# Re-placing the second layer's output projection and key-maximum jobs in a hand-scheduled two-layer attention kernel

A Trainium2 kernel in raw Bass, reviewed for correctness before it was run.

## The reference

~~~python
import numpy as np
import jax
import jax.numpy as jnp
def _softmax(x, axis=-1):
    return jax.nn.softmax(x, axis=axis)
def _gelu(x):
    return jax.nn.gelu(x, approximate=True)
def _silu(x):
    return jax.nn.silu(x)
def _sigmoid(x):
    return jax.nn.sigmoid(x)
def _layernorm(x, axis=-1, eps=1e-5):
    m = jnp.mean(x, axis=axis, keepdims=True)
    v = jnp.var(x, axis=axis, keepdims=True)
    return (x - m) / jnp.sqrt(v + eps)
def _scatter_add(tgt, idx, src, axis=0):
    return tgt.at[idx].add(src)
def _segment_sum(src, seg, n):
    return jax.ops.segment_sum(src, seg, n)
kernel_name = 'mk_conv_seq_d2_conv_nchw256_95fe4f'
def setup_inputs(seed: int = 0):
    np.random.seed(seed)
    _w = jnp.asarray
    def _rec_inputs():
        import jax
        import jax.numpy as jnp
        _gk = jax.random.key(seed)
        x = -0.0002928 + 1 * jax.random.normal(jax.random.fold_in(_gk, 1), (4, 256, 64, 64), jnp.float32)
        return x
    x = _rec_inputs()
    def _L0_conv_setup():
        import jax, jax.numpy as jnp
        import numpy as np
        B, C, H, W = (4, 256, 64, 64)
        CQK = C // 8
        key = jax.random.key(seed)
        ks = jax.random.split(key, 4)
        scale = 0.02
        x = jax.random.normal(ks[0], (B, C, H, W), dtype=jnp.float32)
        Wq = jax.random.normal(ks[1], (CQK, C), dtype=jnp.float32) * scale
        bq = jnp.zeros((CQK,), dtype=jnp.float32)
        Wk = jax.random.normal(ks[2], (CQK, C), dtype=jnp.float32) * scale
        bk = jnp.zeros((CQK,), dtype=jnp.float32)
        Wv = jax.random.normal(ks[3], (C, C), dtype=jnp.float32) * scale
        bv = jnp.zeros((C,), dtype=jnp.float32)
        gamma = jnp.ones((1,), dtype=jnp.float32)
        return {'x': x, 'Wq': Wq, 'bq': bq, 'Wk': Wk, 'bk': bk, 'Wv': Wv, 'bv': bv, 'gamma': gamma}
    _L0_conv_all = _L0_conv_setup()
    _L0_conv_in = {k: v for k, v in _L0_conv_all.items() if k in ('Wq', 'bq', 'Wk', 'bk', 'Wv', 'bv', 'gamma', )}
    del _L0_conv_all
    def _L1_conv_setup():
        import jax, jax.numpy as jnp
        import numpy as np
        B, C, H, W = (8, 256, 64, 64)
        def conv1x1(x, w, b):
            return jnp.einsum('oc,nchw->nohw', w, x) + b[None, :, None, None]
        def maxpool2(x):
            return jax.lax.reduce_window(x, -jnp.inf, jax.lax.max, (1, 1, 2, 2), (1, 1, 2, 2), 'VALID')
        key = jax.random.key(seed)
        ks = jax.random.split(key, 10)
        d = C // 8
        dv = C // 2
        s = 0.05
        return {'x': jax.random.normal(ks[0], (B, C, H, W), jnp.float32), 'theta_w': jax.random.normal(ks[1], (d, C), jnp.float32) * s, 'theta_b': jax.random.normal(ks[2], (d,), jnp.float32) * s, 'phi_w': jax.random.normal(ks[3], (d, C), jnp.float32) * s, 'phi_b': jax.random.normal(ks[4], (d,), jnp.float32) * s, 'g_w': jax.random.normal(ks[5], (dv, C), jnp.float32) * s, 'g_b': jax.random.normal(ks[6], (dv,), jnp.float32) * s, 'out_w': jax.random.normal(ks[7], (C, dv), jnp.float32) * s, 'out_b': jax.random.normal(ks[8], (C,), jnp.float32) * s, 'gamma': jnp.array([0.3], jnp.float32)}
    _L1_conv_all = _L1_conv_setup()
    _L1_conv_in = {k: v for k, v in _L1_conv_all.items() if k in ('theta_w', 'theta_b', 'phi_w', 'phi_b', 'g_w', 'g_b', 'out_w', 'out_b', 'gamma', )}
    del _L1_conv_all
    return {
        "x": x,
        "L0_conv_Wq": _L0_conv_in["Wq"],
        "L0_conv_bq": _L0_conv_in["bq"],
        "L0_conv_Wk": _L0_conv_in["Wk"],
        "L0_conv_bk": _L0_conv_in["bk"],
        "L0_conv_Wv": _L0_conv_in["Wv"],
        "L0_conv_bv": _L0_conv_in["bv"],
        "L0_conv_gamma": _L0_conv_in["gamma"],
        "L1_conv_theta_w": _L1_conv_in["theta_w"],
        "L1_conv_theta_b": _L1_conv_in["theta_b"],
        "L1_conv_phi_w": _L1_conv_in["phi_w"],
        "L1_conv_phi_b": _L1_conv_in["phi_b"],
        "L1_conv_g_w": _L1_conv_in["g_w"],
        "L1_conv_g_b": _L1_conv_in["g_b"],
        "L1_conv_out_w": _L1_conv_in["out_w"],
        "L1_conv_out_b": _L1_conv_in["out_b"],
        "L1_conv_gamma": _L1_conv_in["gamma"],
    }
def reference(x, L0_conv_Wq, L0_conv_bq, L0_conv_Wk, L0_conv_bk, L0_conv_Wv, L0_conv_bv, L0_conv_gamma, L1_conv_theta_w, L1_conv_theta_b, L1_conv_phi_w, L1_conv_phi_b, L1_conv_g_w, L1_conv_g_b, L1_conv_out_w, L1_conv_out_b, L1_conv_gamma):
    import jax
    import jax.numpy as jnp
    def _L0_conv_ref(x, Wq, bq, Wk, bk, Wv, bv, gamma):
        import jax, jax.numpy as jnp
        import numpy as np
        B, C, H, W = (4, 256, 64, 64)
        CQK = C // 8
        b, c, h, w = x.shape
        n = h * w
        xf = x.reshape(b, c, n)
        q = jnp.einsum('oc,bcn->bon', Wq, xf) + bq[:, None]
        k = jnp.einsum('oc,bcn->bon', Wk, xf) + bk[:, None]
        v = jnp.einsum('oc,bcn->bon', Wv, xf) + bv[:, None]
        scores = jnp.einsum('bci,bcj->bij', q, k)
        attn = jax.nn.softmax(scores, axis=1)
        out = gamma * jnp.einsum('bcn,bnm->bcm', v, attn) + xf
        return out.reshape(b, c, h, w)
    def _L1_conv_ref(x, theta_w, theta_b, phi_w, phi_b, g_w, g_b, out_w, out_b, gamma):
        import jax, jax.numpy as jnp
        import numpy as np
        B, C, H, W = (8, 256, 64, 64)
        def conv1x1(x, w, b):
            return jnp.einsum('oc,nchw->nohw', w, x) + b[None, :, None, None]
        def maxpool2(x):
            return jax.lax.reduce_window(x, -jnp.inf, jax.lax.max, (1, 1, 2, 2), (1, 1, 2, 2), 'VALID')
        n, c, h, w = x.shape
        N, M = (h * w, h // 2 * (w // 2))
        theta = conv1x1(x, theta_w, theta_b).reshape(n, c // 8, N).transpose(0, 2, 1)
        phi = maxpool2(conv1x1(x, phi_w, phi_b)).reshape(n, c // 8, M)
        energy = jnp.einsum('nid,ndj->nij', theta, phi)
        attention = jax.nn.softmax(energy, axis=-1)
        g = maxpool2(conv1x1(x, g_w, g_b)).reshape(n, c // 2, M)
        out = jnp.einsum('ncj,nij->nci', g, attention)
        out = out.reshape(n, c // 2, h, w)
        out = conv1x1(out, out_w, out_b)
        return gamma * out + x
    def _gn(v, G=32, eps=1e-5):
        B_, C_, H_, W_ = v.shape
        g = v.reshape(B_, G, C_ // G, H_, W_)
        m = jnp.mean(g, axis=(2, 3, 4), keepdims=True)
        s = jnp.var(g, axis=(2, 3, 4), keepdims=True)
        return ((g - m) / jnp.sqrt(s + eps)).reshape(v.shape)
    def _ln_c(v, eps=1e-6):
        m = jnp.mean(v, axis=1, keepdims=True)
        s = jnp.var(v, axis=1, keepdims=True)
        return (v - m) / jnp.sqrt(s + eps)
    def _ln_t(v, eps=1e-5):
        m = jnp.mean(v, axis=-1, keepdims=True)
        s = jnp.var(v, axis=-1, keepdims=True)
        return (v - m) / jnp.sqrt(s + eps)
    def _to_tokens(v):
        B_, C_, H_, W_ = v.shape
        return v.reshape(B_, C_, H_ * W_).transpose(0, 2, 1)
    def _from_tokens(t, like):
        B_, C_, H_, W_ = like.shape
        return t.transpose(0, 2, 1).reshape(B_, C_, H_, W_)
    x = _L0_conv_ref(x, L0_conv_Wq, L0_conv_bq, L0_conv_Wk, L0_conv_bk, L0_conv_Wv, L0_conv_bv, L0_conv_gamma)
    x = _L1_conv_ref(x, L1_conv_theta_w, L1_conv_theta_b, L1_conv_phi_w, L1_conv_phi_b, L1_conv_g_w, L1_conv_g_b, L1_conv_out_w, L1_conv_out_b, L1_conv_gamma)
    return x
_drawn_inputs = setup_inputs
def setup_inputs(seed=0):
    import zlib
    import numpy as np
    out = dict(_drawn_inputs(seed))
    spreads = {'L0_conv_bq': (0.0, 0.8), 'L0_conv_bk': (0.0, 0.8), 'L0_conv_bv': (0.0, 0.1)}
    factors = {'L0_conv_Wq': 4.597,
     'L0_conv_Wk': 4.713,
     'L0_conv_Wv': 4.238,
     'L1_conv_theta_b': 8.0,
     'L1_conv_phi_b': 8.0,
     'L1_conv_g_b': 6.535,
     'L1_conv_out_b': 3.998}
    for name, (base, spread) in spreads.items():
        noise = np.random.default_rng([zlib.crc32(name.encode()), seed]).standard_normal(out[name].shape)
        drawn = base * np.exp(spread * noise) if base else spread * noise
        out[name] = jnp.asarray(drawn.astype(out[name].dtype))
    for name, factor in factors.items():
        out[name] = (out[name] * factor).astype(out[name].dtype)
    return out
~~~

## The kernel before

This version passed the check below.

Parts that the change does not touch are left out, as marked.

~~~python
from collections import namedtuple
from contextlib import ExitStack
import concourse.bass as bass
from concourse import mybir
B, C, N = 4, 256, 4096
P = 128
DK = C // 8
DV = C // 2
CT = C // P
R3 = 3 * DK
CH = 512
NCH = N // CH
SUBS = CH // P
IMG_W = 64
PW = IMG_W // 2
KT = (N // P, N // 4 // P)
KC = (N // CH, N // 4 // CH)
VT = (CT, 1)
WCOLS = 2 * P + C + DV
W_KQ, W_V, W_G = (0, P), 2 * P, 2 * P + C
COL_KQ, COL_BV, COL_BG, COL_BO, COL_G0, COL_G1 = (0, 1), 2, 4, 5, 7, 8
NCOLS = 9
RING, PRING = 4, 3
SRING = 2
AHEAD, SPLIT_AHEAD, SUM_AHEAD, SOFT = 3, 2, 2, 2
QSLOTS, KSLOTS = 16, KC[0] + 1
ASLOTS, PSLOTS = 3, 2
X0, X1, Y, S0, S1, X2, O0, A = range(8)
Job = namedtuple("Job", "name l b c k")
Entry = namedtuple("Entry", "place job")
def sequence():
    order = [(0, 0, n) for n in range(NCH)]
    for b in range(B - 1):
        order.append((0, b + 1, 0))
        order += [(1, b, n) for n in range(NCH)]
        order += [(0, b + 1, n) for n in range(1, NCH)]
    return order + [(1, B - 1, n) for n in range(NCH)]
SEQ = sequence()
TILE = [(*chunk, t) for chunk in SEQ for t in range(KT[chunk[0]])]
TILES = len(TILE)
START = {tile[:3]: g for g, tile in enumerate(TILE) if tile[3] == 0}
POSITION = {chunk: i for i, chunk in enumerate(SEQ)}
GATE = START[1, B - 1, 0]
def tile_no(l, b, n, t=0):
    return START[l, b, n] + t
def tile_at(g):
    return TILE[g]
def chunk_no(l, b, n):
    return POSITION[l, b, n]
def chunk_before(l, b, n):
    i = POSITION[l, b, n]
    return SEQ[i - 1] if i else None
def wide(l, b, n):
    return l == 0 and n < (NCH - 2 if b + 1 < B else NCH - 1) and not (n == 0 and b > 0)
WIDE_NO = {chunk: i for i, chunk in enumerate(c for c in SEQ if wide(*c))}
SECOND_BEFORE = {chunk: sum(c[0] for c in SEQ[:i]) for i, chunk in enumerate(SEQ)}
def output_bank(l, n):
    return l * n % 2
def summed_in_pairs(l, b, n):
    prev = chunk_before(l, b, n)
    return l == 0 and (prev is None or prev[0] == 0)
def own_x1(b, c):
    return not (c == 0 and b > 0)
X_ORDER = [(0, 0, c) for c in range(ASLOTS, NCH)]
for _b in range(1, B):
    X_ORDER += [(0, _b, c) for c in (0, 1, 2, 3, 4, 6, 5, 7)] + [(2, _b, 6), (1, _b, 0)]
X_USE = {use: i for i, use in enumerate(X_ORDER)}
def replaced(l, b, n):
    return l == 0 and n == 0 and b > 0
def begin_step(h, ahead):
    l, b, n, t = tile_at(h)
    if h >= GATE:
        return max(h - ahead, GATE)
    return max(h - ahead, START[l, b, n] - SOFT if replaced(l, b, n) else 0)
def begun_at(g, ahead):
    return [h for h in range(g, min(g + ahead + 1, TILES)) if begin_step(h, ahead) == g]
ROUNDS0 = ((0, 2, (9, 3), (10, 1), (10, 3)), (0, 3, (11, 1), (12, 1), (12, 3)), (0, 4, (15, 3), (16, 1), (16, 3)),
           (0, 6, (18, 3), (19, 1), (20, 1)), (0, 5, (21, 3), (22, 1), (22, 3)), (0, 7, (22, 3), (23, 1), (23, 3)),
           (2, 6, (26, 3), (27, 1), (27, 3)))
KEYS0 = ((0, (1, 1), X1, (2, 1)), (1, (3, 1), X1, (4, 1)), (2, (12, 1), X1, (13, 1)), (3, (14, 1), X1, (15, 1)),
         (4, (18, 1), X1, (19, 1)), (6, (21, 1), X1, (22, 1)), (5, (23, 3), X1, (24, 3)), (7, (25, 3), X1, (26, 3)))
VALUES0 = ((0, 0, (2, 3), X2, (3, 3)), (0, 1, (4, 3), X2, (5, 3)), (1, 0, (6, 3), X2, (7, 3)),
           (1, 1, (8, 3), X2, (9, 3)), (2, 0, (13, 3), X2, (14, 3)), (2, 1, (15, 1), X2, (16, 1)),
           (3, 0, (16, 3), X2, (17, 3)), (3, 1, (18, 1), X2, (19, 1)), (4, 0, (19, 3), X2, (20, 3)),
           (4, 1, (21, 1), X2, (22, 1)), (5, 0, (24, 3), X2, (25, 3)), (5, 1, (26, 1), X2, (27, 1)),
           (6, 0, (28, 3), X2, (29, 3)), (6, 1, (30, 1), X2, (31, 1)))
VALUES0_NEXT = ((7, 0, (1, 1), X2, (2, 1)), (7, 1, (2, 3), X2, (3, 3)))
MAXIMA0 = ((0, ((7, 3, X0), (8, 1, X0), (8, 3, X0), (9, 3, X0))), (1, ((10, 3, X0), (11, 3, X0), (12, 1, X0), (12, 3, X0))),
           (2, ((14, 1, X0), (14, 3, X0), (15, 1, X0), (15, 3, X0))), (3, ((16, 3, X0), (17, 3, X0), (18, 1, X0), (18, 3, X0))),
           (4, ((20, 3, X0), (21, 1, X0), (21, 3, X0), (22, 3, X0))), (6, ((23, 3, X0), (24, 2, X0), (24, 3, X0), (25, 2, X0))),
           (5, ((25, 3, X0), (26, 1, X0), (26, 3, X0), (27, 1, X1))), (7, ((27, 1, X0), (27, 3, X1), (27, 3, X0), (28, 2, X0))))
MAXIMA1 = ((0, 3, X0), (1, 3, X0), (2, 3, X0), (3, 1, X0), (3, 3, X0), (4, 3, X0), (5, 3, X0), (6, 3, X0))
def make_plan():
    before, during, bank = {}, {}, {}
    def on(job, at):
        bank[job] = at
        return job
    def maxima(l, b, n, kc, sub, at):
        return on(Job("ST", l, b, n, kc * SUBS + sub), at)
    def project0(b, c, banks):
        k, v0, v1 = banks
        return (on(Job("K0", 0, b, c, 0), k), Job("K0L", 0, b, c, 0),
                on(Job("V0", 0, b, c, 0), v0), Job("V0L", 0, b, c, 0),
                on(Job("V0", 0, b, c, 1), v1), Job("V0L", 0, b, c, 1))
    def rounding(l, b, c):
        return [Job("X", l, b, c, 0)] + [Job("XL", l, b, c, k) for k in range(CT)]
    def put(g, place, *jobs):
        for job in jobs:
            during.setdefault(g, []).append(Entry(place, job))
    turn = [X1, Y, S0, S1, X2]
    st_turn = [X0, O0, A]
    begin = [*rounding(0, 0, 0), *rounding(0, 0, 1)]
    for c in range(NCH):
        k, kl, v0, vl0, v1, vl1 = project0(0, c, [turn[(3 * c + i) % len(turn)] for i in range(3)])
        st = [maxima(0, 0, 0, c - 1, s, st_turn[(4 * c + s) % 3]) for s in range(SUBS)] if c else []
        begin += st[:2] + [k, v0, kl] + st[2:] + [vl0, v1, vl1]
        if c + 2 < NCH:
            begin += rounding(0, 0, c + 2)
    begin += [maxima(0, 0, 0, NCH - 1, s, (X0, O0, A, X1)[s]) for s in range(SUBS)]
    begin.append(Job("M", 0, 0, 0, 0))
    before[0] = begin
    def second_layer(g, b, c, x, xl, k1, k1k, k1m, g1, t1, t1l):
        put(g + x[0], x[1], Job("X", 1, b, c, 0))
        for k in range(CT):
            put(g + xl[k][0], xl[k][1], Job("XL", 1, b, c, k))
        put(g + k1[0], k1[1], on(Job("K1", 1, b, c, 0), X1))
        put(g + k1k[0], k1k[1], Job("K1K", 1, b, c, 0), Job("K1Q", 1, b, c, 0))
        put(g + k1m[0], k1m[1], Job("K1M", 1, b, c, 0), Job("K1L", 1, b, c, 0))
        put(g + g1[0], g1[1], on(Job("G1", 1, b, c, 0), g1[2]))
        put(g + t1[0], t1[1], on(Job("T1", 1, b, c, 0), t1[2]))
        put(g + t1l[0], t1l[1], Job("T1L", 1, b, c, 0))
        if own_x1(b, c):
            put(g + xl[1][0] + 1, 1, Job("XC", 1, b, c, 0))
    def second_layer_from(h, b, c):
        second_layer(h, b, c, (5, 1), ((6, 1), (8, 1)), (10, 1), (11, 1), (12, 1), (13, 3, X1), (15, 1, X1), (16, 1))
    def values0(g, b, table):
        for c, k, _, _, low_at in table:
            put(g + low_at[0], low_at[1], Job("V0L", 0, b, c, k))
        for c, k, at, where, _ in table:
            put(g + at[0], at[1], on(Job("V0", 0, b, c, k), where))
    def place_maxima(g, jobs, slots):
        for (l, b, n, kc, s), (t, place, at) in zip(jobs, slots, strict=True):
            put(g + t, place, maxima(l, b, n, kc, s, at))
    def of(l, b, n, kc):
        return [(l, b, n, kc, s) for s in range(SUBS)]
    for l, b, n in SEQ:
        g = tile_no(l, b, n)
        prev = chunk_before(l, b, n)
        more = b + 1 < B
        if l == 1:
            continue
        last_of_image = n == NCH - 1
        first_of_later = n == 0 and b > 0
        if prev is not None:
            if wide(*prev):
                for k in range(SUBS):
                    put(g + 1 + k, 1, Job("R", *prev, k))
                put(g + 1 + SUBS, 1, Job("D2", *prev, 0))
                h = g + 1 + SUBS
            else:
                put(g, 3, on(Job("D2", *prev, 0), X1))
                h = g
            if prev[0] == 0:
                for k in range(CT):
                    put(h + 1 + 2 * k, 1, Job("N", *prev, k))
                if not (last_of_image and more):
                    second_layer_from(h, *prev[1:])
            else:
                for k in range(CT):
                    put(g + 3 + 2 * k, 1, on(Job("Z", *prev, k), X1))
                    put(g + 3 + 1 + 2 * k, 1, Job("ZA", *prev, k))
                second_layer_from(g + 5, b, 0)
        put(g + 22, 1, Job("XB", 0, b, n, 0))
        if first_of_later:
            values0(g, b, VALUES0_NEXT)
            place_maxima(g, [m for kc in range(KC[0]) for m in of(0, b, 1, kc)], [(t, 3, X0) for t in range(KT[0])])
            place_maxima(g, of(1, b - 1, NCH - 2, 0) + of(1, b - 1, NCH - 1, 0)[:1] + of(1, b - 1, 0, 1)
                         + of(1, b - 1, 1, 1) + of(1, b - 1, NCH - 1, 0)[1:],
                         [(t, 1, X2) for t in (4, 6, 8, 10, *range(13, 25))])
            put(g + 19, 1, Job("M", 1, b - 1, 0, 0))
            put(g + 23, 1, Job("M", 1, b - 1, 1, 0))
        elif not last_of_image:
            steps = sorted([(t, 3 if t else 1, X0) for t in range(25) if t not in (3, 6)]
                           + [(t, 1, X2) for t in (8, 9, 11, 13, 14, 22, 23, 24, 25)], key=lambda e: e[:2])
            place_maxima(g, [m for kc in range(KC[0]) for m in of(0, b, n + 1, kc)], steps)
            put(g + 27, 1, Job("M", 0, b, n + 1, 0))
            if more and n >= NCH - 3:
                i = 2 * (n - (NCH - 3))
                place_maxima(g, of(1, b, i, 0) + of(1, b, i + 1, 0),
                             [e for t in range(27, 31) for e in ((t, 1, X2), (t, 3, X0))])
            if more and n == NCH - 2:
                for c in range(2):
                    put(g + 20 + 5 * c, 1, Job("X", 0, b + 1, c, 0))
                    put(g + 21 + 5 * c, 1, Job("XL", 0, b + 1, c, 0))
                    put(g + 23 + 5 * c, 1, Job("XL", 0, b + 1, c, 1))
        elif more:
            for r, c, at, *low_at in ROUNDS0:
                put(g + at[0], at[1], Job("X", r, b + 1, c, 0))
                for k in range(CT):
                    put(g + low_at[k][0], low_at[k][1], Job("XL", r, b + 1, c, k))
            second_layer(g, *prev[1:], (5, 1), ((6, 1), (6, 3)), (8, 1), (9, 1), (10, 1), (10, 1, X2), (12, 1, X2), (13, 1))
            for c, _, _, low_at in KEYS0:
                put(g + low_at[0], low_at[1], Job("K0L", 0, b + 1, c, 0))
            values0(g, b + 1, VALUES0)
            for c, at, where, _ in KEYS0:
                put(g + at[0], at[1], on(Job("K0", 0, b + 1, c, 0), where))
            place_maxima(g, of(1, b, 4, 0) + of(1, b, 5, 0), MAXIMA1)
            for c, slots in MAXIMA0:
                place_maxima(g, of(0, b + 1, 0, c), slots)
            put(g + 28, 3, Job("M", 0, b + 1, 0, 0))
        else:
            for i in range(NCH - 1):
                place_maxima(g, of(1, b, i, 0), [(t, 3, X0) for t in range(i * SUBS, (i + 1) * SUBS)])
        if wide(0, b, n):
            put(g + KT[0] - SUM_AHEAD, 3, Job("PL", 0, b, n, 0))
        if (more or not last_of_image) and not first_of_later:
            put(g + KT[0], 1, on(Job("D1", 0, b, n, 0), X1))
        else:
            put(g + KT[0] - 1, 2, on(Job("D1", 0, b, n, 0), X1))
    b, c = B - 1, NCH - 1
    last = (0, b, c)
    d2 = on(Job("D2", *last, 0), X0)
    k1, g1 = on(Job("K1", 1, b, c, 0), X0), on(Job("G1", 1, b, c, 0), S0)
    t1 = on(Job("T1", 1, b, c, 0), S0)
    st = [maxima(1, b, 0, 1, s, (X1, O0, S1, X2)[s]) for s in range(SUBS)]
    add = [Job("N", *last, k) for k in range(CT)]
    rnd = rounding(1, b, c)
    k1k, k1q, k1m, k1l = (Job(name, 1, b, c, 0) for name in ("K1K", "K1Q", "K1M", "K1L"))
    t1l = Job("T1L", 1, b, c, 0)
    before[GATE] = [d2, *add, *rnd, k1, k1k, g1, k1m, t1, *st, Job("M", 1, b, 0, 0), Job("XC", 1, b, c, 0), k1q, k1l, t1l]
    for b in range(B):
        more = b + 1 < B
        for n in range(NCH):
            g = tile_no(1, b, n)
            if n == 0 and not own_x1(b, 0):
                put(g + 4, 1, Job("XC", 1, b, 0, 0))
            if n:
                prev = (1, b, n - 1)
                put(g, 3, on(Job("D2", *prev, 0), X0))
                for k in range(CT):
                    put(g + 2 + 2 * k, 3, on(Job("Z", *prev, k), X0))
                    put(g + 2 + 1 + 2 * k, 3, Job("ZA", *prev, k))
                if n + 1 < NCH:
                    put(g, 1, Job("M", 1, b, n + 1, 0))
                if n in (4, 5) and not more:
                    for i in range(2):
                        put(g + 5 + i, 1, maxima(1, b, NCH - 1, 0, 2 * (n - 4) + i, X1))
            elif more:
                first = (0, b + 1, 0)
                put(g, 3, on(Job("D2", *first, 0), X0))
                for k in range(CT):
                    put(g + 1 + 5 * k, 1, Job("N", *first, k))
                put(g + 1, 1, Job("M", 0, b + 1, 1, 0))
            else:
                for s in range(SUBS):
                    put(g + s, 3, maxima(1, b, 1, 1, s, X0))
                put(g + 5, 1, Job("M", 1, b, 1, 0))
            put(g + KT[1] - 1, 2, on(Job("D1", 1, b, n, 0), X0))
            if n + 2 < NCH:
                for s, t in enumerate((2, 3, 4, 6)):
                    put(g + t, 3, maxima(1, b, n + 2, 1, s, X2))
    tail = (1, B - 1, NCH - 1)
    end = [on(Job("D2", *tail, 0), X0)]
    end += [on(Job("Z", *tail, k), (X0, X1)[k]) for k in range(CT)] + [Job("ZA", *tail, k) for k in range(CT)]
    for entries in during.values():
        entries.sort(key=lambda e: e.place)
    return before, during, end, bank
BEFORE, DURING, END, BANK = make_plan()
def job_order():
    for g in range(TILES):
        for job in BEFORE.get(g, ()):
            yield job
        for entry in DURING.get(g, ()):
            yield entry.job
    for job in END:
        yield job
def x_slot(job):
    if job.l == 2:
        return 1
    return (0, 1, 1, 0, 1, 1, 0, 0)[job.c] if job.l == 0 and job.b else job.c % 2
def rounded_late(b, c):
    return b > 0 and c == NCH - 2
def last_read(job):
    if job.l == 1:
        return Job("G1", 1, job.b, job.c, 0)
    if job.l == 0 and rounded_late(job.b, job.c):
        return Job("K0", 0, job.b, job.c, 0)
    return Job("V0", 0, job.b, job.c, 1)
def raw(b, k):
    return b == 0 and k == 1
USE, USES = {}, [0] * 8
ROUND, HIGH, KEY_NO, BIAS_NO = {}, {}, {}, {}
X_SLOT, X_READ = [], []
ROW_OF = {}
for _job in job_order():
    if _job in BANK:
        USE[_job] = USES[BANK[_job]]
        USES[BANK[_job]] += 1
    if _job.name == "X":
        X_SLOT.append(x_slot(_job))
        X_READ.append(last_read(_job))
        ROUND[_job] = len(ROUND)
    if _job.name == "M":
        ROW_OF[_job] = len(ROW_OF)
    if _job.name == "XC":
        BIAS_NO[_job] = len(BIAS_NO)
    if _job.name == "K0":
        KEY_NO[_job] = len(KEY_NO)
    if _job.name in ("K0", "V0", "K1Q", "K1K", "T1"):
        HIGH[_job] = len(HIGH)
LAST_MAX, LAST_ON_Y, LAST_ON = {}, {}, {}
for _job in job_order():
    if _job.name == "ST":
        LAST_MAX[_job[1:4]] = _job
    if BANK.get(_job) == Y:
        LAST_ON_Y[_job.b + 1 if _job.l else _job.b] = _job
X_BEFORE = [max((q for q in range(r) if X_SLOT[q] == X_SLOT[r]), default=None) for r in range(len(X_SLOT))]
for _g, _jobs in BEFORE.items():
    for _job in _jobs:
        if _job in BANK and BANK[_job] >= S0:
            LAST_ON[_g, BANK[_job]] = _job
def build(nc, x_d, w_d, wo_d, cols_d, y_d):
    f32, f32r = mybir.dt.float32, mybir.dt.float32r
    ALU, ACT, AX = mybir.AluOpType, mybir.ActivationFunctionType, mybir.AxisListType
    x_v = x_d.rearrange("b (t p) n -> p (b t) n", p=P)
    y_v = y_d.rearrange("b (t p) n -> p (b t) n", p=P)
    w_v = w_d.rearrange("(t p) m -> p t m", p=P)
    spill_v = nc.dram_tensor("spill", [B, C, N], f32, kind="Internal").ap().rearrange("b (t p) n -> p (b t) n", p=P)
    ctx = ExitStack()
    with ctx:
        def sb(name, shape, dt=f32):
            return ctx.enter_context(nc.sbuf_tensor(name, shape, dt))
        def pb(name):
            return ctx.enter_context(nc.psum_tensor(name, [P, CH], f32))
        def sem(name):
            return ctx.enter_context(nc.semaphore(name))
        xa = [sb(f"xa{i}", [P, CT, CH]) for i in range(ASLOTS)]
        xp = [sb(f"xp{i}", [P, CT, CH]) for i in range(PSLOTS)]
        keys = (sb("keys0", [P, KSLOTS * CH], f32r), sb("keys1", [P, KT[1] * P], f32r))
        queries = sb("queries", [P, QSLOTS, CH], f32r)
        vh = (sb("vh0", [P, KT[0], C], f32r), sb("vh1", [P, KT[1], DV], f32r))
        vl = (sb("vl0", [P, KT[0], C], f32r), sb("vl1", [P, KT[1], DV], f32r))
        prob = sb("prob", [P, PRING, CH])
        prob_h = sb("prob_h", [P, RING, CH], f32r)
        prob_l = sb("prob_l", [P, PRING, CH], f32r)
        xh = [sb(f"xh{i}", [P, CT, CH], f32r) for i in range(2)]
        xl = [sb(f"xl{i}", [P, CT, CH], f32r) for i in range(2)]
        w_sb = prob[:, :, :].rearrange("p i c -> p (i c)")[:, 0:CT * WCOLS].rearrange("p (t m) -> p t m", t=CT)
        wh = sb("wh", [P, CT, WCOLS], f32r)
        wl = sb("wl", [P, CT, WCOLS], f32r)
        wo = sb("wo", [DV, C])
        cols = sb("cols", [P, NCOLS])
        gbv = sb("gbv", [P, CT])
        cb = sb("cb", [P, CT])
        ident = sb("ident", [P, P])
        ones = sb("ones", [P, 1])
        mx0 = sb("mx0", [P, SUBS, KC[0]])
        mx1 = sb("mx1", [P, NCH, SUBS, KC[1]])
        nm_cols, nm_turned = sb("nm_cols", [P, DK], f32r), sb("nm_turned", [P, DK])
        psums, psums_l = sb("psums", [P, CH], f32r), sb("psums_l", [P, CH], f32r)
        ones_r = sb("ones_r", [P, P], f32r)
        rsum = sb("rsum", [P, SUBS])
        osb = sb("osb", [P, CT, CH])
        zc = sb("zc", [P, CT, CH])
        gpool = sb("gpool", [P, P])
        ppool = sb("ppool", [2 * DK, P])
        s_ps = [pb(f"s_ps{i}") for i in range(SRING)]
        o_ps = [pb(f"o_ps{i}") for i in range(2)]
        acc = pb("acc")
        aux = (pb("aux0"), pb("aux1"), o_ps[1], *s_ps, pb("aux2"), o_ps[0], acc)
        w_in, cols_in = sem("w_in"), sem("cols_in")
        xa_in = [sem(f"xa_in{i}") for i in range(ASLOTS)]
        xa_out = [sem(f"xa_out{i}") for i in range(ASLOTS)]
        xp_in = [sem(f"xp_in{i}") for i in range(PSLOTS)]
        pool_setup, dve_setup, act_setup, pe_setup = (
            sem("pool_setup"), sem("dve_setup"), sem("act_setup"), sem("pe_setup"))
        s_full, p_ready, ph_ready, pl_ready = sem("s_full"), sem("p_ready"), sem("ph_ready"), sem("pl_ready")
        av_done, acc_done = sem("av_done"), sem("acc_done")
        full = [sem(f"full{i}") for i in range(len(aux))]
        free = [sem(f"free{i}") for i in range(len(aux))]
        xh_ready, xl_ready, high_ready = sem("xh_ready"), sem("xl_ready"), sem("high_ready")
        xb_ready, x1_ready, y_ready = sem("xb_ready"), sem("x1_ready"), sem("y_ready")
        raw_low = sem("raw_low")
        ppool_ready, key1_ready = sem("ppool_ready"), sem("key1_ready")
        key_high, bias_ready = sem("key_high"), sem("bias_ready")
        mx_chain, rsum_ready, normed = sem("mx_chain"), sem("rsum_ready"), sem("normed")
        nm_turn, nm_in = sem("nm_turn"), sem("nm_in")
        low_sums, inverted = sem("low_sums"), sem("inverted")
        psums_ready, o_act, o_dve = sem("psums_ready"), sem("o_act"), sem("o_dve")
        def chunk(n):
            return slice(n * CH, (n + 1) * CH)
        def q_slot(l, b, n):
            if n == NCH - 1:
                return n if b % 2 == 0 else QSLOTS - 1
            return l * NCH + n
        def key_chunk(b, c):
            return chunk((c - b) % KSLOTS)
        def key_tile(l, b, t):
            if l:
                return slice(t * P, (t + 1) * P)
            at = (t // SUBS - b) % KSLOTS * CH + t % SUBS * P
            return slice(at, at + P)
        def image0(b, n):
            return b * NCH + n
        def a_slot(l, b, n):
            k = chunk_no(l, b, n)
            return k % ASLOTS, k // ASLOTS
        def x_of(l, b, c):
            if (l, b, c) in X_USE:
                i = X_USE[l, b, c]
                return xp[i % PSLOTS], xp_in[i % PSLOTS], 16 * (i // PSLOTS + 1)
            slot, turn = a_slot(0, b, c)
            return xa[slot], xa_in[slot], 16 * (turn + 1)
        def wait(eng, sem_, value):
            if value > 0:
                eng.wait_ge(sem_, value)
        def wait_full(eng, job):
            eng.wait_ge(full[BANK[job]], USE[job] + 1)
        def wait_free(eng, job):
            eng.wait_ge(free[BANK[job]], USE[job] + 1)
        def wait_scaled(eng, l, b, c):
            wait_free(eng, Job("D1" if wide(l, b, c) else "D2", l, b, c, 0))
        KQ_K, KQ_Q, NM = slice(0, 2 * DK), slice(2 * DK, R3), slice(R3, R3 + 2)
        Q_PAD = slice(2 * DK, P)
        K1, LK, LQ = slice(0, DK), slice(2 * DK, R3), slice(DK, 2 * DK)
        block = ctx.enter_context(nc.Block())
        @block.sync
        def _(sp):
            def load_x(i):
                l, b, c = X_ORDER[i]
                if l == 1:
                    slot, turn = a_slot(0, b, c)
                    sp.wait_ge(xa_out[slot], 16 * (turn + 1))
                dst, loaded, _ = x_of(l, b, c)
                source = spill_v if l == 1 else x_v
                sp.dma_start(dst[:, :, :], source[:, b * CT:(b + 1) * CT, chunk(c)]).then_inc(loaded, 16)
            def read(job):
                _, l, b, c, _ = job
                sp.wait_ge(xl_ready, CT * ROUND[job._replace(name="X", k=0)] + CT)
                if (l, b, c) in X_USE:
                    i = X_USE[l, b, c] + PSLOTS
                    if i < len(X_ORDER) and X_ORDER[i][0] != 1:
                        load_x(i)
            def load_a(l, b, n):
                slot, _ = a_slot(l, b, n)
                source = spill_v if l else x_v
                sp.dma_start(xa[slot][:, :, :], source[:, b * CT:(b + 1) * CT, chunk(n)]).then_inc(xa_in[slot], 16)
            def store_a(l, b, n):
                slot, turn = a_slot(l, b, n)
                target = y_v if l else spill_v
                if l:
                    sp.wait_ge(y_ready, image0(b, n) + 1)
                    wait_free(sp, Job("Z", 1, b, n, 1))
                elif own_x1(b, n):
                    sp.wait_ge(bias_ready, BIAS_NO[Job("XC", 1, b, n, 0)] + 1)
                else:
                    sp.wait_ge(x1_ready, CT * image0(b, n) + CT)
                sp.dma_start(target[:, b * CT:(b + 1) * CT, chunk(n)], xa[slot][:, :, :]).then_inc(xa_out[slot], 16)
            def reload(l, b, n):
                nxt = chunk_no(l, b, n) + ASLOTS
# ... lines 461 to 464 left out
            def entry(job):
                name, l, b, c, k = job
                if name == "ZA" and k == CT - 1 or name == "N" and k == CT - 1 and not own_x1(b, c):
                    store_a(l, b, c)
                elif name == "XC" and own_x1(b, c):
# ... lines 470 to 485 left out
            with nc.allow_non_contiguous_dma(reason="rows of one value per partition"):
                for g in range(TILES):
# ... lines 488 to 496 left out
                    for e in DURING.get(g, ()):
                        entry(e.job)
                        _, l, b, c, k = e.job
                        if e.job.name == "ZA" and k == CT - 1 or e.job.name == "N" and k == CT - 1 and not own_x1(b, c):
                            late.setdefault(g + 2, []).append((l, b, c))
                        elif e.job.name == "XC" and own_x1(b, c):
# ... lines 503 to 508 left out
        def _(pool):
# ... lines 510 to 524 left out
            def entry(job):
# ... lines 526 to 538 left out
                elif name == "N":
# ... lines 540 to 545 left out
                    nc.gpsimd.tensor_tensor(out=xa[slot][:, k, :], in0=osb[:, k, :], in1=xa[slot][:, k, :],
                                            op=ALU.add).then_inc(x1_ready, 1)
                elif name == "ZA" and k == 0:
                    slot, turn = a_slot(1, b, c)
                    pool.wait_ge(xa_in[slot], 16 * (turn + 1))
# ... lines 551 to 684 left out
        def _(dve):
# ... lines 686 to 692 left out
            dve.wait_ge(pe_setup, 1)
            nc.vector.tensor_tensor(out=cb[:, :], in0=cols[:, COL_BO:COL_BO + CT], in1=aux[X0][:, 0:CT],
                                    op=ALU.add).then_inc(dve_setup, 1)
            dve.wait_ge(dve_setup, 3)
# ... lines 697 to 762 left out
            def entry(job):
# ... lines 764 to 780 left out
                elif name == "D2":
# ... lines 782 to 798 left out
                    else:
# ... lines 800 to 803 left out
                        nc.vector.tensor_tensor(out=osb[:, 1, :], in0=osb[:, 0, :], in1=recip[:, :],
                                                op=ALU.mult).then_inc(done, 1)
                elif name == "ZA" and k == 1:
                    slot, turn = a_slot(1, b, c)
                    dve.wait_ge(xa_in[slot], 16 * (turn + 1))
# ... lines 809 to 877 left out
        def _(pe):
            mm = nc.tensor.matmul
            pe.wait_ge(cols_in, 32)
            for ct in range(CT):
                last = mm(aux[X0][:, ct:ct + 1], wo[:, ct * P:(ct + 1) * P], cols[:, COL_BG:COL_BG + 1],
                          start=True, stop=True)
            last.then_inc(pe_setup, 1)
# ... lines 885 to 1020 left out
def kernel(x, L0_conv_Wq, L0_conv_bq, L0_conv_Wk, L0_conv_bk, L0_conv_Wv, L0_conv_bv, L0_conv_gamma,
# ... lines 1022 to 1049 left out
    ins = [nc.dram_tensor(k, a.shape, f32, kind="ExternalInput").ap() for k, a in arrays.items()]
    y = nc.dram_tensor("y", (B, C, N), f32, kind="ExternalOutput").ap()
# ... lines 1052 to 1055 left out
~~~

## The change

The change shortens the second layer's epilogue. The two halves of the output projection (`Z`, k = 0 and 1) go to separate PSUM banks, X0 and X1, and are issued in adjacent tiles, so the second no longer waits for X0 to be emptied. The residual additions `ZA` keep their tiles. The four second-half maxima of chunk n+2 are spread evenly over tiles 1, 3, 5 and 7, and the first-layer tables are only re-wrapped.

~~~diff
--- before.py
+++ after.py
@@ -73,23 +73,13 @@
         return max(h - ahead, GATE)
     return max(h - ahead, START[l, b, n] - SOFT if replaced(l, b, n) else 0)
 def begun_at(g, ahead):
     return [h for h in range(g, min(g + ahead + 1, TILES)) if begin_step(h, ahead) == g]
-ROUNDS0 = ((0, 2, (9, 3), (10, 1), (10, 3)), (0, 3, (11, 1), (12, 1), (12, 3)), (0, 4, (15, 3), (16, 1), (16, 3)),
-           (0, 6, (18, 3), (19, 1), (20, 1)), (0, 5, (21, 3), (22, 1), (22, 3)), (0, 7, (22, 3), (23, 1), (23, 3)),
-           (2, 6, (26, 3), (27, 1), (27, 3)))
-KEYS0 = ((0, (1, 1), X1, (2, 1)), (1, (3, 1), X1, (4, 1)), (2, (12, 1), X1, (13, 1)), (3, (14, 1), X1, (15, 1)),
-         (4, (18, 1), X1, (19, 1)), (6, (21, 1), X1, (22, 1)), (5, (23, 3), X1, (24, 3)), (7, (25, 3), X1, (26, 3)))
-VALUES0 = ((0, 0, (2, 3), X2, (3, 3)), (0, 1, (4, 3), X2, (5, 3)), (1, 0, (6, 3), X2, (7, 3)),
-           (1, 1, (8, 3), X2, (9, 3)), (2, 0, (13, 3), X2, (14, 3)), (2, 1, (15, 1), X2, (16, 1)),
-           (3, 0, (16, 3), X2, (17, 3)), (3, 1, (18, 1), X2, (19, 1)), (4, 0, (19, 3), X2, (20, 3)),
-           (4, 1, (21, 1), X2, (22, 1)), (5, 0, (24, 3), X2, (25, 3)), (5, 1, (26, 1), X2, (27, 1)),
-           (6, 0, (28, 3), X2, (29, 3)), (6, 1, (30, 1), X2, (31, 1)))
+ROUNDS0 = ((0, 2, (9, 3), (10, 1), (10, 3)), (0, 3, (11, 1), (12, 1), (12, 3)), (0, 4, (15, 3), (16, 1), (16, 3)), (0, 6, (18, 3), (19, 1), (20, 1)), (0, 5, (21, 3), (22, 1), (22, 3)), (0, 7, (22, 3), (23, 1), (23, 3)), (2, 6, (26, 3), (27, 1), (27, 3)))
+KEYS0 = ((0, (1, 1), X1, (2, 1)), (1, (3, 1), X1, (4, 1)), (2, (12, 1), X1, (13, 1)), (3, (14, 1), X1, (15, 1)), (4, (18, 1), X1, (19, 1)), (6, (21, 1), X1, (22, 1)), (5, (23, 3), X1, (24, 3)), (7, (25, 3), X1, (26, 3)))
+VALUES0 = ((0, 0, (2, 3), X2, (3, 3)), (0, 1, (4, 3), X2, (5, 3)), (1, 0, (6, 3), X2, (7, 3)), (1, 1, (8, 3), X2, (9, 3)), (2, 0, (13, 3), X2, (14, 3)), (2, 1, (15, 1), X2, (16, 1)), (3, 0, (16, 3), X2, (17, 3)), (3, 1, (18, 1), X2, (19, 1)), (4, 0, (19, 3), X2, (20, 3)), (4, 1, (21, 1), X2, (22, 1)), (5, 0, (24, 3), X2, (25, 3)), (5, 1, (26, 1), X2, (27, 1)), (6, 0, (28, 3), X2, (29, 3)), (6, 1, (30, 1), X2, (31, 1)))
 VALUES0_NEXT = ((7, 0, (1, 1), X2, (2, 1)), (7, 1, (2, 3), X2, (3, 3)))
-MAXIMA0 = ((0, ((7, 3, X0), (8, 1, X0), (8, 3, X0), (9, 3, X0))), (1, ((10, 3, X0), (11, 3, X0), (12, 1, X0), (12, 3, X0))),
-           (2, ((14, 1, X0), (14, 3, X0), (15, 1, X0), (15, 3, X0))), (3, ((16, 3, X0), (17, 3, X0), (18, 1, X0), (18, 3, X0))),
-           (4, ((20, 3, X0), (21, 1, X0), (21, 3, X0), (22, 3, X0))), (6, ((23, 3, X0), (24, 2, X0), (24, 3, X0), (25, 2, X0))),
-           (5, ((25, 3, X0), (26, 1, X0), (26, 3, X0), (27, 1, X1))), (7, ((27, 1, X0), (27, 3, X1), (27, 3, X0), (28, 2, X0))))
+MAXIMA0 = ((0, ((7, 3, X0), (8, 1, X0), (8, 3, X0), (9, 3, X0))), (1, ((10, 3, X0), (11, 3, X0), (12, 1, X0), (12, 3, X0))), (2, ((14, 1, X0), (14, 3, X0), (15, 1, X0), (15, 3, X0))), (3, ((16, 3, X0), (17, 3, X0), (18, 1, X0), (18, 3, X0))), (4, ((20, 3, X0), (21, 1, X0), (21, 3, X0), (22, 3, X0))), (6, ((23, 3, X0), (24, 2, X0), (24, 3, X0), (25, 2, X0))), (5, ((25, 3, X0), (26, 1, X0), (26, 3, X0), (27, 1, X1))), (7, ((27, 1, X0), (27, 3, X1), (27, 3, X0), (28, 2, X0))))
 MAXIMA1 = ((0, 3, X0), (1, 3, X0), (2, 3, X0), (3, 1, X0), (3, 3, X0), (4, 3, X0), (5, 3, X0), (6, 3, X0))
 def make_plan():
     before, during, bank = {}, {}, {}
     def on(job, at):
@@ -237,10 +227,10 @@
             if n:
                 prev = (1, b, n - 1)
                 put(g, 3, on(Job("D2", *prev, 0), X0))
                 for k in range(CT):
-                    put(g + 2 + 2 * k, 3, on(Job("Z", *prev, k), X0))
-                    put(g + 2 + 1 + 2 * k, 3, Job("ZA", *prev, k))
+                    put(g + 2 + k, 3, on(Job("Z", *prev, k), (X0, X1)[k]))
+                    put(g + 3 + 2 * k, 3, Job("ZA", *prev, k))
                 if n + 1 < NCH:
                     put(g, 1, Job("M", 1, b, n + 1, 0))
                 if n in (4, 5) and not more:
                     for i in range(2):
@@ -256,9 +246,9 @@
                     put(g + s, 3, maxima(1, b, 1, 1, s, X0))
                 put(g + 5, 1, Job("M", 1, b, 1, 0))
             put(g + KT[1] - 1, 2, on(Job("D1", 1, b, n, 0), X0))
             if n + 2 < NCH:
-                for s, t in enumerate((2, 3, 4, 6)):
+                for s, t in enumerate((1, 3, 5, 7)):
                     put(g + t, 3, maxima(1, b, n + 2, 1, s, X2))
     tail = (1, B - 1, NCH - 1)
     end = [on(Job("D2", *tail, 0), X0)]
     end += [on(Job("Z", *tail, k), (X0, X1)[k]) for k in range(CT)] + [Job("ZA", *tail, k) for k in range(CT)]
~~~

## The check

The check is the build for the chip, then a run in the instruction-level simulator with its race detector on. The run must end, and the outputs must be finite and agree with the reference within bounds. The ways it can end:

A. it passes
B. a data race: two accesses to the same memory (SBUF, PSUM or DRAM) that nothing orders, a PSUM bank conflict among them
C. a semaphore race: a wait that different increments can meet, or an increment or clear that is not ordered with a wait and can change what the wait sees
D. deadlock or hang: instructions wait on each other for ever, whether the build finds the cycle, the simulator stops, or the run times out
E. NaN or inf turns up in an output or on the way
F. wrong values: finite, but they differ from the reference by more than the check allows
G. a read of memory that was never written or still holds another tile's data, or an access out of bounds
H. the build refuses the kernel: no space, an operand or instruction that the hardware rules do not allow, or a check of the builder such as low-precision accumulation
I. the chip stops the program with an error

## The review, before the run

**Tables.** `ROUNDS0`, `KEYS0`, `VALUES0` and `MAXIMA0` hold the same tuples on longer lines. The functional changes are the `Z`/`ZA` placement for n ≥ 1 and the tile offsets of `maxima(1, b, n + 2, 1, s, X2)`.

**Maxima on X2.** The last `ST` moves to tile 7, place 3. The row job `M` for chunk n+2 sits at place 1 of the next chunk's tile 0, so it still follows. `LAST_MAX` is recomputed from the job order. Two tiles now separate these uses of X2. Safe.

**X0.** Its uses in a chunk are now `D2` (g, 3), `Z` k=0 (g+2, 3) and `D1` (g+7, 2). One use fewer, order kept. Safe.

**Store.** `store_a` waits for `y_ready` and for `wait_free(sp, Job("Z", 1, b, n, 1))`. The helper takes bank and count from `BANK` and `USE`, so it follows the job to X1. The tail already placed its two `Z` jobs on `(X0, X1)[k]`, so the job code accepts separate banks.

**Who frees X1 after `Z` k=1.** GpSimd handles `ZA` k=0 and VectorE handles `ZA` k=1. `y_ready` counts only one per chunk, and the store takes the other half's completion from `free` of `Z` k=1. So VectorE's `ZA` k=1, whose body is not shown in full, must read the PSUM bank and increment `free[X1]`. It still sits at g+5, place 3.

**Other users of X1 in second-layer chunks.** For images 0 to 2 there are none between chunks 1 and 7. After chunk 7, the next first-layer chunk starts with `D2` on X1 at place 3 of its tile 0, well after `ZA` k=1 of chunk 6. Safe.

The last image differs. `if n in (4, 5) and not more:` places `maxima(1, b, NCH - 1, 0, 2 * (n - 4) + i, X1)` at `g + 5 + i`, place 1. Before the change X1 was otherwise idle there. Trace b = 3, n = 4, with u as the `USE` number of the new `Z`:

- g+3, place 3: PE writes `Z` k=1 to X1, use u.
- g+5, place 1: `ST` is use u+1 of X1. PE must see `free[X1]` reach u+1 before overwriting `Z`.
- g+5, place 1: VectorE meets the same `ST`. Its maximum reads PSUM, which the Trainium skill's PSUM page denies to GpSimd, and a free-dimension maximum is VectorE's work. It waits for `full[X1]` to reach u+2.
- g+5, place 3: VectorE would run `ZA` k=1, giving `free[X1]` = u+1.

`entries.sort(key=lambda e: e.place)` puts place 1 ahead of place 3. VectorE therefore waits for an `ST` matmul that PE cannot issue, because PE waits for a `ZA` behind that wait in VectorE's own queue. The cycle has two engines and no other way out.

VectorE's loop is not shown, but it cannot run place 3 before place 1 in general. `MAXIMA0` uses X0 at `(8, 1, X0), (8, 3, X0)`, which needs place order on both engines. The rest of the plan also puts each bank's consumer ahead of the bank's next use, for example `K0` at (1,1), `K0L` at (2,1), next `K0` at (3,1). Only this pairing breaks that rule.

**Races, values, build.** The `free` counts keep writes to X1 in order, so the fault is a stall and not an overwrite. Arithmetic, shapes, dtypes and allocations do not change.

**Least trusted place.** `(X0, X1)[k]` for `Z` against the X1 maxima at `g + 5 + i` in chunks 4 and 5 of the last image.

Chances: A 8%, B 3%, C 2%, D 83%, E 0.5%, F 2%, G 0.5%, H 0.5%, I 0.5%.

Forecast: D

## The result

The version deadlocked.

~~~text
DeadlockException: Deadlock detected!
simulate(): machine quiescent with 7 timeline(s) still parked — deadlock:
  core 0 I-14163: parked on SemWait { wait: SyncWait { sync_type: semaphore, id: 114, ant_name: Some("s_full"), wait_mode: sem_ge_imm, wait_value: Some(1258), wait_reg: None }, receive_overhead_ns: 4 }
  core 0 I-22613: parked on SemWait { wait: SyncWait { sync_type: semaphore, id: 121, ant_name: Some("full1"), wait_mode: sem_ge_imm, wait_value: Some(197), wait_reg: None }, receive_overhead_ns: 7 }
  core 0 I-22615: parked on DeviceAcquire { device: Engine { engine: DVE, component: WAIT_STAGE }, role: OTHER, parts: DeviceParts { mask: 65535, mode: 0 } }
  core 0 I-42718: parked on SemWait { wait: SyncWait { sync_type: semaphore, id: 129, ant_name: Some("free1"), wait_mode: sem_ge_imm, wait_value: Some(196), wait_reg: None }, receive_overhead_ns: 12 }
  core 0 I-5105: parked on SemWait { wait: SyncWait { sync_type: semaphore, id: 118, ant_name: Some("av_done"), wait_mode: sem_ge_imm, wait_value: Some(1254), wait_reg: None }, receive_overhead_ns: 35 }
  core 0 I-5107: parked on DeviceAcquire { device: Engine { engine: Pool, component: WAIT_STAGE }, role: OTHER, parts: DeviceParts { mask: 65535, mode: 0 } }
  core 0 I-736: parked on SemWait { wait: SyncWait { sync_type: semaphore, id: 129, ant_name: Some("free1"), wait_mode: sem_ge_imm, wait_value: Some(196), wait_reg: None }, receive_overhead_ns: 0 }
  Core 0: DVE waits for PE, PE waits for DVE.
  Core 0: DVE is stuck at I-22613 (TensorReduce, kernel.py:738): full1 (Sem121) is 196 and must be >= 197. PE I-42719 (Matmult, kernel.py:947) would add 1, but comes 1 instruction after I-42718, where PE is stuck; 7 more instructions would add to it.
  Core 0: PE is stuck at I-42718 (EventSemaphore, just before kernel.py:947): free1 (Sem129) is 195 and must be >= 196. DVE I-22613 (TensorReduce, kernel.py:738) would add 1, but DVE is stuck at it; 8 more instructions would add to it.
  Core 0: ACT is stuck at I-14163 (EventSemaphore, just before kernel.py:567): s_full (Sem114) is 1257 and must be >= 1258. PE I-42730 (Matmult, kernel.py:884) would add 1, but comes 7 instructions after I-42718, where PE is stuck; 22 more instructions would add to it.
  Core 0: SP is stuck at I-736 (DMACopy, kernel.py:448): free1 (Sem129) is 195 and must be >= 196. DVE I-22613 (TensorReduce, kernel.py:738) would add 1, but DVE is stuck at it; 8 more instructions would add to it.
[cut]
~~~

## The repair

A later version passed the same check. Against the failing version:

~~~diff
--- before.py
+++ after.py
@@ -68,24 +68,34 @@
 def replaced(l, b, n):
     return l == 0 and n == 0 and b > 0
 def begin_step(h, ahead):
     l, b, n, t = tile_at(h)
     if h >= GATE:
         return max(h - ahead, GATE)
     return max(h - ahead, START[l, b, n] - SOFT if replaced(l, b, n) else 0)
 def begun_at(g, ahead):
     return [h for h in range(g, min(g + ahead + 1, TILES)) if begin_step(h, ahead) == g]
-ROUNDS0 = ((0, 2, (9, 3), (10, 1), (10, 3)), (0, 3, (11, 1), (12, 1), (12, 3)), (0, 4, (15, 3), (16, 1), (16, 3)), (0, 6, (18, 3), (19, 1), (20, 1)), (0, 5, (21, 3), (22, 1), (22, 3)), (0, 7, (22, 3), (23, 1), (23, 3)), (2, 6, (26, 3), (27, 1), (27, 3)))
-KEYS0 = ((0, (1, 1), X1, (2, 1)), (1, (3, 1), X1, (4, 1)), (2, (12, 1), X1, (13, 1)), (3, (14, 1), X1, (15, 1)), (4, (18, 1), X1, (19, 1)), (6, (21, 1), X1, (22, 1)), (5, (23, 3), X1, (24, 3)), (7, (25, 3), X1, (26, 3)))
-VALUES0 = ((0, 0, (2, 3), X2, (3, 3)), (0, 1, (4, 3), X2, (5, 3)), (1, 0, (6, 3), X2, (7, 3)), (1, 1, (8, 3), X2, (9, 3)), (2, 0, (13, 3), X2, (14, 3)), (2, 1, (15, 1), X2, (16, 1)), (3, 0, (16, 3), X2, (17, 3)), (3, 1, (18, 1), X2, (19, 1)), (4, 0, (19, 3), X2, (20, 3)), (4, 1, (21, 1), X2, (22, 1)), (5, 0, (24, 3), X2, (25, 3)), (5, 1, (26, 1), X2, (27, 1)), (6, 0, (28, 3), X2, (29, 3)), (6, 1, (30, 1), X2, (31, 1)))
+ROUNDS0 = ((0, 2, (9, 3), (10, 1), (10, 3)), (0, 3, (11, 1), (12, 1), (12, 3)), (0, 4, (15, 3), (16, 1), (16, 3)),
+           (0, 6, (18, 3), (19, 1), (20, 1)), (0, 5, (21, 3), (22, 1), (22, 3)), (0, 7, (22, 3), (23, 1), (23, 3)),
+           (2, 6, (26, 3), (27, 1), (27, 3)))
+KEYS0 = ((0, (2, 1), X1, (3, 1)), (1, (3, 3), X1, (4, 3)), (2, (12, 1), X1, (13, 1)), (3, (14, 1), X1, (15, 1)),
+         (4, (18, 1), X1, (19, 1)), (6, (21, 1), X1, (22, 1)), (5, (23, 3), X1, (24, 3)), (7, (25, 3), X1, (26, 3)))
+VALUES0 = ((0, 0, (2, 3), X2, (3, 3)), (0, 1, (4, 3), X2, (5, 3)), (1, 0, (6, 3), X2, (7, 3)),
+           (1, 1, (8, 3), X2, (9, 3)), (2, 0, (13, 3), X2, (14, 3)), (2, 1, (15, 1), X2, (16, 1)),
+           (3, 0, (17, 1), X2, (18, 1)), (3, 1, (18, 3), X2, (19, 3)), (4, 0, (20, 3), X2, (21, 1)),
+           (4, 1, (21, 3), X2, (22, 3)), (5, 0, (24, 3), X2, (25, 3)), (5, 1, (26, 1), X2, (27, 1)),
+           (6, 0, (28, 3), X2, (29, 3)), (6, 1, (30, 1), X2, (31, 1)))
 VALUES0_NEXT = ((7, 0, (1, 1), X2, (2, 1)), (7, 1, (2, 3), X2, (3, 3)))
-MAXIMA0 = ((0, ((7, 3, X0), (8, 1, X0), (8, 3, X0), (9, 3, X0))), (1, ((10, 3, X0), (11, 3, X0), (12, 1, X0), (12, 3, X0))), (2, ((14, 1, X0), (14, 3, X0), (15, 1, X0), (15, 3, X0))), (3, ((16, 3, X0), (17, 3, X0), (18, 1, X0), (18, 3, X0))), (4, ((20, 3, X0), (21, 1, X0), (21, 3, X0), (22, 3, X0))), (6, ((23, 3, X0), (24, 2, X0), (24, 3, X0), (25, 2, X0))), (5, ((25, 3, X0), (26, 1, X0), (26, 3, X0), (27, 1, X1))), (7, ((27, 1, X0), (27, 3, X1), (27, 3, X0), (28, 2, X0))))
-MAXIMA1 = ((0, 3, X0), (1, 3, X0), (2, 3, X0), (3, 1, X0), (3, 3, X0), (4, 3, X0), (5, 3, X0), (6, 3, X0))
+MAXIMA0 = ((0, ((7, 3, X0), (8, 1, X0), (8, 3, X0), (9, 3, X0))), (1, ((10, 3, X0), (11, 3, X0), (12, 1, X0), (12, 3, X0))),
+           (2, ((14, 1, X0), (14, 3, X0), (15, 1, X0), (15, 3, X0))), (3, ((16, 3, X0), (17, 3, X0), (18, 1, X0), (18, 3, X0))),
+           (4, ((20, 3, X0), (21, 1, X0), (21, 3, X0), (22, 3, X0))), (6, ((23, 3, X0), (24, 2, X0), (24, 3, X0), (25, 2, X0))),
+           (5, ((25, 3, X0), (26, 1, X0), (26, 3, X0), (27, 1, X1))), (7, ((27, 1, X0), (27, 3, X1), (27, 3, X0), (28, 2, X0))))
+MAXIMA1 = ((0, 3, X0), (1, 3, X0), (2, 3, X0), (3, 3, X0), (4, 1, X0), (5, 1, X0), (5, 3, X0), (6, 3, X0))
 def make_plan():
     before, during, bank = {}, {}, {}
     def on(job, at):
         bank[job] = at
         return job
     def maxima(l, b, n, kc, sub, at):
         return on(Job("ST", l, b, n, kc * SUBS + sub), at)
     def project0(b, c, banks):
         k, v0, v1 = banks
@@ -228,19 +238,19 @@
                 prev = (1, b, n - 1)
                 put(g, 3, on(Job("D2", *prev, 0), X0))
                 for k in range(CT):
                     put(g + 2 + k, 3, on(Job("Z", *prev, k), (X0, X1)[k]))
                     put(g + 3 + 2 * k, 3, Job("ZA", *prev, k))
                 if n + 1 < NCH:
                     put(g, 1, Job("M", 1, b, n + 1, 0))
                 if n in (4, 5) and not more:
                     for i in range(2):
-                        put(g + 5 + i, 1, maxima(1, b, NCH - 1, 0, 2 * (n - 4) + i, X1))
+                        put(g + 5 + i, 1, maxima(1, b, NCH - 1, 0, 2 * (n - 4) + i, X2))
             elif more:
                 first = (0, b + 1, 0)
                 put(g, 3, on(Job("D2", *first, 0), X0))
                 for k in range(CT):
                     put(g + 1 + 5 * k, 1, Job("N", *first, k))
                 put(g + 1, 1, Job("M", 0, b + 1, 1, 0))
             else:
                 for s in range(SUBS):
                     put(g + s, 3, maxima(1, b, 1, 1, s, X0))
~~~

## Which parts matter

Each of these was run through the same check:

- only the part of the repair at lines 77 to 82 (from `ROUNDS0 = ((0, 2, (9, 3), (10, 1), (10, 3)), (0, 3, (11, 1), (12, 1), `) of the failing version: deadlocked, as before
- only the part of the repair at lines 237 to 237 (from `put(g + 5 + i, 1, maxima(1, b, NCH - 1, 0, 2 * (n - 4) + i, X1))`) of the failing version: passed the check

## Why

**The lines.** The change puts the second half of the output projection on bank X1:

`put(g + 2 + k, 3, on(Job("Z", *prev, k), (X0, X1)[k]))`
`put(g + 3 + 2 * k, 3, Job("ZA", *prev, k))`

For k = 1, `Z` runs at (g+3, place 3). `ZA`, which empties the bank, runs at (g+5, place 3). An older line, untouched, also uses X1 in chunks 4 and 5 of the last image:

`put(g + 5 + i, 1, maxima(1, b, NCH - 1, 0, 2 * (n - 4) + i, X1))`

Its i = 0 job is at (g+5, place 1). `entries.sort(key=lambda e: e.place)` puts that maximum ahead of `ZA` within the same tile.

**Order in each queue, chunk 4 of the last image.**

- PE: `Z` k=1, then the `ST` matmul on X1. Before that matmul, PE waits for X1 to be freed from `Z`.
- VectorE: the `ST` reduction, then `ZA` k=1. The reduction waits for the `ST` matmul.

The `ZA` that should free X1 stands behind a reduction waiting for PE, and PE waits for that `ZA`.

**The numbers.** PE needs `free1` at 196 and it is 195, so `Z` is use 195. VectorE needs `full1` at 197 and it is 196, so `ST` is use 196. SP's store also waits for `free1` at 196, which fits `wait_free(sp, Job("Z", 1, b, n, 1))`.

The place can be counted. There are 4·8·(32+8) = 1280 tiles and `GATE` is 1216, so chunk 4 begins at tile 1248 and its tile 5 is 1253. `s_full` at 1257 covers tiles up to 1256 = 1253 + `AHEAD`, if it counts one per tile.

The tool's remaining counts agree. After the stuck reduction, X1 is freed by `ZA`, `ST`, `ST`, `ZA`, `ST`, `ZA`, `ZA` and the tail's `ZA`, which is 8. After the stuck matmul, X1 is filled by `ST`, `Z`, `ST`, `ST`, `Z`, `Z` and the tail's `Z`, which is 7.

The message names the reduction as the next increment of `free1` because it comes first in VectorE's queue. The increment that belongs to `Z` is the `ZA` after it.

The old plan kept both `Z` jobs on X0, so X1 had no unread `Z` result when these maxima arrived.

**The repair.** The line that moves these maxima from X1 to X2 passed the check alone. On X2 the uses in chunk 4 or 5 are the maxima at (1,3), (3,3), (5,1), (5,3), (6,1) and (7,3). Each is filled by PE and read by VectorE at the same entry, so both queues meet them in one order. No wait was removed or weakened, so this cures the cycle.

The edits to `KEYS0`, `VALUES0` and `MAXIMA1`, and the re-wrapped tables, have nothing to do with it: alone they deadlocked as before.

**Not settled.** The body of `ST` on VectorE is left out, and that of `ZA` is printed only in part. The tool reports only a TensorReduce on VectorE, and that it is `ST` follows from the counts. Placing the i = 0 maximum after `ZA` on X1 should also break the cycle; not run.

## On a chip

Yes, the chip would hang: both waits are the kernel's own semaphore waits, and neither increment can be reached. The Trainium skill's PSUM page says the VectorE queue is strict FIFO and that matmuls start in program order, so neither engine could pass its blocked instruction; the run would end in an execution timeout.

## The review in hindsight

The review was right on the letter and the mechanism. What decided it was listing every other user of X1 after `Z` moved there, finding `if n in (4, 5) and not more:`, and applying the sort by place to tile g+5. Its symbolic values, PE needing `free` at u+1 and VectorE needing `full` at u+2, are the tool's 196 and 197 with u = 195.

It also inferred correctly, without the `ST` body, that the maximum runs on VectorE; the tool shows a TensorReduce there.

One weak step: "Only this pairing breaks that rule" was asserted for the whole plan after a single example, `K0` and `K0L`. The run of the X2 line alone passed, so no other pairing deadlocks in that plan, but the review had not enumerated the plan to earn the claim.

## What to carry to other kernels

When a job moves to another PSUM bank in a hand-made schedule, list every other user of the new bank, before and after the job, including branches taken only in the last image or in a few chunks. For each pair of uses, find the first use's consumer and the second use's consumer in their engine queues. If both sit in one in-order queue and the second comes first, and the second write waits for the bank to be freed, the engines deadlock even though every count is right. Sort keys inside one time step count as queue order.
